# A change to a kernel

A Trainium2 kernel in raw Bass. Each change is traced through the code before it is run; then its result is given, and at the end why.

## The inputs

The reference program's inputs, by name, type and shape:

~~~text
x: float32 [8, 256, 256]
ctx_1024: float32 [8, 120, 256]
mask_BxSxS2_bk1: bool [8, 256, 120]
L0_xattn_Wq: float32 [256, 1024]
L0_xattn_bq: float32 [1024]
L0_xattn_Wk: float32 [256, 1024]
L0_xattn_bk: float32 [1024]
L0_xattn_Wv: float32 [256, 1024]
L0_xattn_bv: float32 [1024]
L0_xattn_Wo: float32 [1024, 256]
L0_xattn_bo: float32 [256]
L0_ffn_Wg: float32 [256, 8]
L0_ffn_W1: float32 [8, 256, 1024]
L0_ffn_b1: float32 [8, 1024]
L0_ffn_W2: float32 [8, 1024, 256]
L0_ffn_b2: float32 [8, 256]
L0_ffn_Ws1: float32 [256, 1024]
L0_ffn_bs1: float32 [1024]
L0_ffn_Ws2: float32 [1024, 256]
L0_ffn_bs2: float32 [256]
~~~

## The kernel

This version passes the check below. Parts that the changes do not touch are left out, as marked.

~~~python
import concourse.bass as bass
from concourse import mybir
from contextlib import ExitStack
F32 = mybir.dt.float32
F32R = mybir.dt.float32r
BF16 = mybir.dt.bfloat16
I32 = mybir.dt.int32
U32 = mybir.dt.uint32
U8 = mybir.dt.uint8
ALU = mybir.AluOpType
ACT = mybir.ActivationFunctionType
AX = mybir.AxisListType
def xattn_moe_kernel(nc, x, ctx_in, mask, wq, bq, wk, bk, wv, bv, wo, bo,
                     wg, w1, b1, w2, b2, ws1, bs1, ws2, bs2, out):
    B, S, C = x.shape
    SK = ctx_in.shape[1]
    HD = wq.shape[1]
    D = 64
    P = 128
    KC = C // P
    PAIRS = HD // P
    TILES = B * S // P
    GB = 2
    G = B // GB
    GT = TILES // G
    QT = S // P
    GW = GT * P
    N = G * PAIRS
# ... lines 29 to 31 left out
    NE = wg.shape[1]
    F = w1.shape[2]
    NF = F // P
    TE = TILES * NE
    NBLK = 2 * TILES + NE - 1
    NOBODY = B * S
    ROW = C + 9
    MASKED = -1e30
    U = 4
    XU = 6
    WCOLS = KC * HD
    HALF = HD // 2
    NBIAS = 3 * PAIRS + NF + NE * NF
    es = ExitStack()
    with es:
        def sem(name):
            return es.enter_context(nc.semaphore(name))
        def sb(name, shape, dt, stack=es):
            return stack.enter_context(nc.sbuf_tensor(name, shape, dt))
# ... lines 51 to 57 stand in the diff
        wq_lo, wq_hi = sb("wq_lo", [P, WCOLS], F32R, w), sb("wq_hi", [P, WCOLS], F32R, w)
        wo_lo, wo_hi = sb("wo_lo", [P, WCOLS], F32R, w), sb("wo_hi", [P, WCOLS], F32R, w)
        w.close()
        wv_raw, _wv = sb("wv_raw", [P, WCOLS], F32), sb("wv_rest", [P, WCOLS], F32)
        wk_raw, _wk = sb("wk_raw", [P, WCOLS], F32), sb("wk_rest", [P, WCOLS], F32)
        wq_raw, w1b1 = sb("wq_raw", [P, WCOLS], F32), sb("w1b1", [P, WCOLS], F32)
        wo_raw, w1b3 = sb("wo_raw", [P, WCOLS], F32), sb("w1b3", [P, WCOLS], F32)
        aT_hi = sb("aT_hi", [P, PAIRS, GW], F32R)
        aT_lo = sb("aT_lo", [P, PAIRS, GW], F32R)
        xT_hi = sb("xT_hi", [P, KC, GW], F32R)
        xT_lo = sb("xT_lo", [P, KC, GW], F32R)
        xg = sb("xg", [P, GT, C], F32)
        bias_t = sb("bias_t", [P, NBIAS], F32)
        brows = sb("brows", [NBIAS, P], F32)
        bo_bc = sb("bo_bc", [P, C], F32)
        bs2_bc = sb("bs2_bc", [P, C], F32)
        padrow = sb("padrow", [P, ROW], F32)
        startsi = sb("startsi", [P, NE], I32)
        ebi = sb("ebi", [P, 2, NBLK], I32)
        lg = sb("lg", [P, TILES, NE], F32)
# ... lines 78 to 86 left out
        epst = sb("epst", [P, GT], F32)
        nmax = sb("nmax", [P, 2, 2, GT], F32)
        ssum = sb("ssum", [P, 2, 2, GT], F32)
        rsum = sb("rsum", [P, 2, 2, GT], F32)
        below = sb("below", [P, P], BF16)
        onesb = sb("onesb", [P, P], BF16)
# ... lines 93 to 98 stand in the diff
        zg_lo = sb("zg_lo", [P, G - 1, KC, GW], F32R, z)
        a = ExitStack()
        ctxb = sb("ctxb", [SK, GB, C], F32, a)
        masku = sb("masku", [P, GT, SK], U8, a)
        maskb = sb("maskb", [P, GT, SK], BF16, a)
        cT_hi = sb("cT_hi", [P, KC, GB * SK], F32R, a)
        cT_lo = sb("cT_lo", [P, KC, GB * SK], F32R, a)
        vals = sb("vals", [SK, GB, HD], F32, a)
        qh = sb("qh", [P, 2, GW], F32, a)
        kh = sb("kh", [P, 2, GB * SK], F32, a)
        pT = sb("pT", [SK, 2, GT, P], F32, a)
# ... lines 110 to 115 stand in the diff
        xsT = sb("xsT", [P, 2, KC, P], F32, zm)
        yb = sb("yb", [P, 2, C], F32, zm)
        yw = sb("yw", [P, 2, C], F32, zm)
# ... lines 119 to 125 stand in the diff
        assign = sb("assign", [P, NE, TILES], BF16, am)
        inc = sb("inc", [P, NE, TILES], F32, am)
        pos = sb("pos", [P, NE, TILES], F32, am)
        falling = sb("falling", [P, NE], F32, am)
        blockno = sb("blockno", [P, NBLK], F32, am)
        cnti = sb("cnti", [P, NE], I32, am)
        blocks = sb("blocks", [P, NE], F32, am)
        ends = sb("ends", [P, NE], F32, am)
        starts = sb("starts", [P, NE], F32, am)
        cmpb = sb("cmpb", [P, NBLK, NE - 1], F32, am)
        ebf = sb("ebf", [P, NBLK], F32, am)
        place = sb("place", [P, 2, TILES], I32, am)
        nop = sb("nop", [P, 1], F32, am)
        am.close()
        zm.close()
        ps = ExitStack()
# ... lines 142 to 144 left out
        bank_s = [pb("bank_s0"), pb("bank_s1")]
        bank_t = [pb("bank_t0"), pb("bank_t1")]
        ps.close()
        bank_d = [bank_q, bank_k, bank_t[0], bank_t[1]]
        bank_h, bank_x, bank_y = bank_s, bank_o, bank_m
        names = """pad padded ve brow_in b_t biased bo_in bq_s xg_in mask_in ctx_in w_hi w_lo w_lo_pool wg_in wg_s bs2_in bs2_s const zeros iot
# ... lines 151 to 157 stand in the diff
        xs_in = [sem(f"xs_in{i}") for i in range(XU)]
        x_v = x.rearrange("b (t p) c -> p (b t) c", p=P)
        m_v = mask.rearrange("b (t p) k -> p (b t) k", p=P)
        ctx_v = ctx_in.rearrange("b k c -> k b c")
        out_f = out.rearrange("b s c -> (b s) c")
        out_v = out.rearrange("b (t p) c -> p (b t) c", p=P)
        rows_v = lambda w: w.rearrange("(k p) n -> p k n", p=P)
        halves = lambda t, h: t[:, :].rearrange("p (k n) -> p k n", k=KC)[:, :, h * HALF:(h + 1) * HALF]
        PIECES = []
        for name, h in (("k", 0), ("q", 0), ("v", 0), ("v", 1), ("q", 1), ("k", 1)):
            src, homes = {"q": (wq, (wq_raw, wq_lo, wq_hi)), "k": (wk, (wk_raw, wk_lo, wk_hi)), "v": (wv, (wv_raw, wv_lo, wv_hi))}[name]
            PIECES.append((rows_v(src)[:, :, h * HALF:(h + 1) * HALF],) + tuple(halves(t, h) for t in homes))
        PIECES.append((rows_v(wo),) + tuple(t[:, :].rearrange("p (k n) -> p k n", n=C) for t in (wo_raw, wo_lo, wo_hi)))
# ... lines 171 to 176 stand in the diff
        b1_all = bias_t[:, 3 * PAIRS + NF:].rearrange("p (e f) -> p e f", e=NE)
        def x_banks(g):
            return bank_q, bank_k if g else bank_o
        def zT(lo, g):
            if g == G - 1:
                return xT_lo if lo else xT_hi
            return (zg_lo if lo else zg_hi)[:, g, :, :]
        def three(o, st, mo, first, last):
            nc.tensor.matmul(o, st(0), mo(0), start=first, stop=False)
            nc.tensor.matmul(o, st(0), mo(1), start=False, stop=False)
            return nc.tensor.matmul(o, st(1), mo(0), start=False, stop=last)
# ... lines 188 to 193 left out
        POOL_LO = NF + NF // 2
# ... lines 195 to 198 left out
                eng.wait_ge(s["h_lo_dve"], n - POOL_LO + 1)
        at_assign, at_exp = [], []
        with nc.Block() as block:
            @block.sync
            def _(sp):
                def load_piece(i):
# ... lines 205 to 211 stand in the diff
                sp.dma_start(xg[:, :, :], x_v[:, 0:GT, :]).then_inc(s["xg_in"], 16)
                sp.dma_start(ctxb[:, :, :], ctx_v[:, 0:GB, :]).then_inc(s["ctx_in"], 16)
                for i in range(2):
                    load_piece(i)
# ... lines 216 to 222 stand in the diff
                    sp.wait_ge(s["xbo"], 2 * g)
# ... lines 224 to 240 stand in the diff
                    e = sp.value_load(ebi[0:1, 0, i:i + 1], min_val=0, max_val=NE - 1)
                    sp.dma_start(w1_home[i], w1[bass.ds(e, 1), :, :].rearrange("a (k p) n -> p (a k) n", p=P)).then_inc(w1_in[i], 16)
                store(1)
                sp.wait_ge(s["hp"], 3 * NF)
                sp.dma_start(b2_bc[:, :, :], b2.rearrange("(a e) c -> a e c", a=1).broadcast_to([P, NE, C])).then_inc(s["b2in"], 16)
                store(2)
# ... lines 247 to 257 stand in the diff
            def _(pool):
                pool.dma_start(bo_bc[:, :], bo.rearrange("(a n) -> a n", a=1).broadcast_to([P, C])).then_inc(s["bo_in"], 16)
                pool.dma_start(bs2_bc[:, :], bs2.rearrange("(a n) -> a n", a=1).broadcast_to([P, C])).then_inc(s["bs2_in"], 16)
                def rsqrt(stat):
                    pool.wait_ge(s["dv_ag"], stat * GT + GT)
                    nc.gpsimd.tensor_tensor(vareps[:, :], mv[:, :, 1], epst[:, :], ALU.add).then_inc(s["ve"], 1)
                    pool.wait_ge(s["ve"], stat + 1)
                    nc.gpsimd.tensor_tensor(rstd[:, :], vareps[:, :], mhalf[:, :], ALU.pow).then_inc(s["dv_rs"], 1)
                def add_row(dst, src, row, done):
                    nc.gpsimd.tensor_tensor(dst, src, row[:, :].rearrange("p (a c) -> p a c", a=1).broadcast_to([P, 2, C]),
# ... lines 268 to 274 left out
                def piece_lo(i, part=slice(None)):
                    pool.wait_ge(s["w_hi"], i + 1 + (part.start or 0) // 2)
                    raw, low, high = (v[:, part, :] for v in PIECES[i][1:])
                    nc.gpsimd.tensor_tensor(low, raw, high.bitcast(F32), ALU.subtract).then_inc(s["w_lo_pool"], 1)
                def scale(n):
                    for h in range(2):
                        pool.wait_ge(s["rc"], 2 * n + h + 1)
# ... lines 282 to 287 stand in the diff
                    nc.gpsimd.tensor_tensor(low[:, q], raw[:, q], high[:, q].bitcast(F32), ALU.subtract).then_inc(s[name + "_lo"], 1)
                nc.gpsimd.memset(mhalf[:, :], -0.5).then_inc(s["zeros"], 1)
                nc.gpsimd.memset(epst[:, :], EPS).then_inc(s["zeros"], 1)
                nc.gpsimd.memset(ident[:, :], 0.0).then_inc(s["zeros"], 1)
                nc.gpsimd.memset(identb[:, :], 0.0).then_inc(s["zeros"], 1)
                pool.wait_ge(s["zeros"], 4)
# ... lines 294 to 305 left out
                nc.gpsimd.iota(iotas[:, NE:NE + TILES], pattern=[[P, TILES]], base=0, channel_multiplier=1).then_inc(s["iot"], 1)
                nc.gpsimd.iota(iotas[:, NE + TILES:], pattern=[[1, NBLK]], base=0, channel_multiplier=0).then_inc(s["iot"], 1)
# ... lines 308 to 310 left out
                nc.gpsimd.memset(padrow[:, :], 0.0).then_inc(s["pad"], 1)
# ... lines 312 to 315 left out
                pool.wait_ge(s["pad"], 1)
                nc.gpsimd.memset(padrow[:, C:C + 1].bitcast(I32), NOBODY).then_inc(s["pad"], 1)
                for n in range(N):
                    g, p = n // PAIRS, n % PAIRS
                    scale(n)
                    if n in (1, 4, 5, 6):
                        c = (1, 4, 5, 6).index(n)
                        piece_lo(6, slice(2 * c, 2 * c + 2))
# ... lines 324 to 327 left out
                    if g + 1 < G and p in (2, 3):
                        pool.wait_ge(s["xg_in"], 16 * (g + 2))
                        add_bo(g + 1, p - 2)
                    if g + 1 < G and p == 4:
                        rsqrt(ln1_stat(g + 1))
                    if g and p in ((5, 6) if g + 1 < G else (3, 4)):
# ... lines 334 to 339 stand in the diff
                def hidden_lo(n):
                    pool.wait_ge(s["h_hi"], n + 1)
                    nc.gpsimd.tensor_tensor(hT_lo[:, n % NF, :], sh[:, n % 2, :], hT_hi[:, n % NF, :].bitcast(F32),
                                            ALU.subtract).then_inc(s["h_lo_pool"], 1)
                hidden_lo(0)
                hidden_lo(1)
# ... lines 346 to 349 left out
                pool.wait_ge(s["placed"], 1)
                pool.wait_ge(s["padded"], 16)
                for t in range(TILES):
                    for c in range(2):
                        nc.gpsimd.indirect_dma_start(
                            out=slots, out_offset=bass.IndirectOffsetOnAxis(ap=place[:, c, t:t + 1].bitcast(U32), axis=0),
                            in_=xrows[:, t, :], in_offset=None).then_inc(s["scat"], 16)
                nc.gpsimd.memset(nop[:, :], 0.0).then_inc(s["nopped"], 1)
                last_token = pool.to_reg(B * S - 1)
                pool.wait_ge(s["outst"], 16 * G)
                for i in range(NBLK):
                    pool.wait_ge(s["yw_s"], i + 1)
                    if i:
                        pool.wait_ge(s["added"], 16 * i)
                    pool.wait_ge(s["nopped"], i + 1)
                    nc.gpsimd.tensor_tensor(nop[:, :], nop[:, :], nop[:, :], ALU.add).then_inc(s["nopped"], 1)
                    nc.gpsimd.indirect_dma_start(
                        out=out_f, out_offset=bass.IndirectOffsetOnAxis(ap=xs[:, i % XU, C:C + 1].bitcast(U32), axis=0),
                        in_=yw[:, i % 2, :], in_offset=None, bounds_check=last_token, oob_is_err=False,
                        compute_op=ALU.add).then_inc(s["added"], 16)
                pool.wait_ge(s["added"], 16 * NBLK)
            @block.vector
            def _(dve):
# ... lines 373 to 380 left out
                def normalize(tile, done, stat, dst, tiles=range(GT)):
                    dve.wait_ge(s["dv_rs"], stat + 1)
                    for t in tiles:
                        nc.vector.tensor_scalar(dst(t), tile(t), mv[:, t, 0:1], rstd[:, t:t + 1],
                                                ALU.subtract, ALU.mult).then_inc(s[done], 1)
                def piece_lo(i):
                    dve.wait_ge(s["w_hi"], i + 1)
                    _, raw, low, high = PIECES[i]
                    nc.vector.tensor_tensor(low, raw, high.bitcast(F32), ALU.subtract).then_inc(s["w_lo"], 1)
# ... lines 390 to 395 left out
                def x_turned(g):
                    for k in range(KC):
                        dve.wait_ge(s["xt_hi"], g * KC + k + 1)
                        nc.vector.tensor_tensor(xT_lo[:, k, :], x_banks(g)[k][:, :], xT_hi[:, k, :].bitcast(F32),
                                                ALU.subtract).then_inc(s["xt_lo"], 1)
                def c_turned(g):
                    dve.wait_ge(s["ct_hi"], g + 1)
                    nc.vector.tensor_tensor(cT_lo[:, :, :].rearrange("p k n -> p (k n)"), bank_m[:, 0:KC * GB * SK],
                                            cT_hi[:, :, :].bitcast(F32).rearrange("p k n -> p (k n)"),
                                            ALU.subtract).then_inc(s["ct_lo"], 1)
                def values(g, h):
                    dve.wait_ge(s["vp"], 4 * g + 2 * h + 2)
# ... lines 408 to 422 left out
                def pt_out(n):
                    for h in range(2):
                        dve.wait_ge(s["tp"], 2 * n + h + 1)
                        if n:
                            dve.wait_ge(s["pv"], n)
                        nc.vector.tensor_copy(pT[:, h, :, :].rearrange("p t q -> p (t q)"), bank_t[h][0:SK, :]).then_inc(s["pt"], 1)
                def a_lo(n):
                    dve.wait_ge(s["a_hi"], n + 1)
                    p = n % PAIRS
                    nc.vector.scalar_tensor_tensor(out=aT_lo[:, p, :], in0=bank_o[:, :], scalar=bqk[:, 2, p:p + 1],
                                                   in1=aT_hi[:, p, :].bitcast(F32), op0=ALU.add, op1=ALU.subtract).then_inc(s["a_lo"], 1)
# ... lines 434 to 439 left out
                def z_lo(g, k, bank):
                    dve.wait_ge(s["z_hi"], g * KC + k + 1)
                    nc.vector.tensor_tensor(zT(1, g)[:, k, :], bank[:, :], zT(0, g)[:, k, :].bitcast(F32), ALU.subtract).then_inc(s["z_lo"], 1)
# ... lines 443 to 446 left out
                def ln2(g):
                    normalize(lambda t: xall[:, g * GT + t, :], "ln2", ln2_stat(g), lambda t: xrows[:, g * GT + t, 0:C])
# ... lines 449 to 452 left out
                normalize(x_tile, "ln1", 0, lambda t: xrows[:, t, 0:C])
# ... lines 454 to 460 left out
                for n in range(N):
# ... lines 462 to 474 left out
                    if 1 <= p < PAIRS - 1 and n + 1 < N:
# ... lines 476 to 491 left out
                    if n == 1:
                        dve.wait_ge(s["wg_in"], 17)
                        nc.vector.tensor_tensor(wg_lo[:, :, :], wg_raw[:, :, :], wg_hi[:, :, :].bitcast(F32), ALU.subtract).then_inc(s["wg_s"], 1)
# ... lines 495 to 515 left out
                a_lo(N - 2)
                pt_out(N - 1)
                a_lo(N - 1)
                steps = [0]
                def link(ins):
                    steps[0] += 1
                    ins.then_inc(s["rdve"], 1)
                    dve.wait_ge(s["rdve"], steps[0])
                def over(v, n):
                    return v.rearrange("p (t a) -> p t a", a=1).broadcast_to([P, v.shape[1], n])
                dve.wait_ge(s["pv"], N)
                dve.wait_ge(s["iot"], 8)
                link(nc.vector.tensor_copy(falling[:, :], iotas[:, 0:NE]))
                link(nc.vector.tensor_copy(xrows[:, :, C].bitcast(I32), iotas[:, NE:NE + TILES]))
                link(nc.vector.tensor_copy(blockno[:, :], iotas[:, NE + TILES:]))
# ... lines 531 to 541 left out
                link(nc.vector.tensor_tensor(rt["d"][:, :, :], lg[:, :, :], over(rm["m"][:, :], NE), ALU.subtract))
                at_exp.append(steps[0])
                dve.wait_ge(s["rexp"], 1)
                link(nc.vector.tensor_reduce(rm["sum"][:, :], rt["p"][:, :, :], AX.X, ALU.add))
                link(nc.vector.reciprocal(rm["rs"][:, :], rm["sum"][:, :]))
                link(nc.vector.tensor_tensor(rt["p"][:, :, :], rt["p"][:, :, :], over(rm["rs"][:, :], NE), ALU.mult))
                fall = falling[:, :].rearrange("p (a e) -> p a e", a=1).broadcast_to([P, TILES, NE])
# ... lines 549 to 564 left out
                link(nc.vector.tensor_tensor(rm["w2"][:, :], rm["m2"][:, :], rm["rden"][:, :], ALU.mult))
                link(nc.vector.tensor_tensor(rt["eq"][:, :, :], rt["oh1"][:, :, :], over(rm["w1"][:, :], NE), ALU.mult))
                link(nc.vector.tensor_tensor(rt["tmp"][:, :, :], rt["oh2"][:, :, :], over(rm["w2"][:, :], NE), ALU.mult))
                link(nc.vector.tensor_tensor(xrows[:, :, C + 1:C + 1 + NE], rt["eq"][:, :, :], rt["tmp"][:, :, :], ALU.add))
                dve.wait_ge(s["rpre"], 1)
                pre = bank_m[:, 0:TE].rearrange("p (e t) -> p e t", t=TILES)
                tot = bank_m[:, TE:2 * TE].rearrange("p (e t) -> p e t", t=TILES)
                flat1 = lambda v: v.rearrange("p e t -> p (e t)")
                link(nc.vector.tensor_tensor_scan(flat1(inc[:, :, :]), flat1(reset[:, :, :]), bank_m[:, TE:2 * TE], 0.0, ALU.mult, ALU.add))
                link(nc.vector.tensor_scalar(cnti[:, :], inc[:, :, TILES - 1], float(P - 1), None, ALU.add))
# ... lines 575 to 577 left out
                link(nc.vector.tensor_tensor(starts[:, :], ends[:, :], blocks[:, :], ALU.subtract))
                link(nc.vector.tensor_tensor(pos[:, :, :], inc[:, :, :], tot, ALU.subtract))
                link(nc.vector.tensor_tensor(pos[:, :, :], pos[:, :, :], pre, ALU.add))
                link(nc.vector.scalar_tensor_tensor(out=pos[:, :, :], in0=over(starts[:, :], TILES), scalar=float(P),
# ... lines 582 to 587 left out
                nc.vector.tensor_copy(startsi[:, :], starts[:, :]).then_inc(s["placed"], 1)
                link(nc.vector.tensor_tensor(cmpb[:, :, :], over(blockno[:, :], NE - 1),
                                             starts[:, 1:NE].rearrange("p (a e) -> p a e", a=1).broadcast_to([P, NBLK, NE - 1]), ALU.is_ge))
                link(nc.vector.tensor_reduce(ebf[:, :], cmpb[:, :, :], AX.X, ALU.add))
                link(nc.vector.tensor_copy(ebi[:, 0, :], ebf[:, :]))
                dve.wait_ge(s["placed"], 1)
                nc.vector.tensor_scalar(ebi[:, 1, :], ebi[:, 0, :], 1, None, ALU.bitwise_and).then_inc(s["ebready"], 1)
                def shared_sum(g):
                    for t in range(GT):
                        dve.wait_ge(s["yp"], GT * g + t + 1)
# ... lines 598 to 600 left out
                        nc.vector.scalar_tensor_tensor(out=xa, in0=bank_d[t][:, 0:C], scalar=SHARED, in1=xa,
                                                       op0=ALU.mult, op1=ALU.add).then_inc(s["ysum"], 1)
                for g in range(G):
                    for f in range(NF):
                        n = g * NF + f
                        if n >= POOL_LO:
                            dve.wait_ge(s["h_hi"], n + 1)
                            nc.vector.tensor_tensor(hT_lo[:, f, :], sh[:, n % 2, :], hT_hi[:, f, :].bitcast(F32),
                                                    ALU.subtract).then_inc(s["h_lo_dve"], 1)
                        if g and f == (3 if g == 1 else 1):
                            shared_sum(g - 1)
                shared_sum(G - 1)
# ... lines 613 to 623 stand in the diff
                                            ALU.add).then_inc(s["yadd"], 1)
                    if i >= 2:
                        dve.wait_ge(s["added"], 16 * (i - 1))
                    dve.wait_ge(s["yadd"], i + 1)
# ... lines 628 to 634 stand in the diff
                row = 0
                for v in (bq, bk, bv, bs1):
                    r = v.rearrange("(a p) -> a p", p=P)
                    act.dma_start(brows[row:row + r.shape[0], :], r).then_inc(s["brow_in"], 16)
                    row += r.shape[0]
                act.dma_start(brows[row:, :], b1.rearrange("e (f p) -> (e f) p", p=P)).then_inc(s["brow_in"], 16)
                act.dma_start(wg_raw[:, :, :], wg.rearrange("(k p) n -> p k n", p=P)).then_inc(s["wg_in"], 16)
                def piece_hi(i, part=slice(None)):
                    act.wait_ge(wraw_in[i], 16)
                    nc.scalar.activation(PIECES[i][3][:, part, :], PIECES[i][1][:, part, :], ACT.Copy).then_inc(s["w_hi"], 1)
                def x_turned(g):
                    for k in range(KC):
                        act.wait_ge(s["xt"], g * KC + k + 1)
                        nc.scalar.activation(xT_hi[:, k, :], x_banks(g)[k][:, :], ACT.Copy).then_inc(s["xt_hi"], 1)
                def c_turned(g):
                    act.wait_ge(s["ct"], g + 1)
                    nc.scalar.activation(cT_hi[:, :, :], bank_m[:, 0:KC * GB * SK], ACT.Copy).then_inc(s["ct_hi"], 1)
                def values(g, h):
                    act.wait_ge(s["vp"], 4 * g + 2 * h + 1)
                    nc.scalar.activation(vals[:, 0, h * 512:(h + 1) * 512], (bank_m, bank_t[0])[h][0:SK, :], ACT.Copy).then_inc(s["v_act"], 1)
# ... lines 655 to 660 left out
                def exps(n):
                    for h in range(2):
# ... lines 663 to 665 left out
                        for t in range(GT):
                            st = (slice(None), n % 2, h, slice(t, t + 1))
                            last = nc.scalar.activation(pr[:, n % 2, h, t, :], bank_s[h][:, t * SK:(t + 1) * SK], ACT.Exp,
                                                        bias=nmax[st], accum_out=ssum[st])
                        last.then_inc(s["ex"], 1)
                def a_hi(n):
                    act.wait_ge(s["pv"], n + 1)
# ... lines 673 to 678 stand in the diff
                    nc.scalar.activation(lg[:, g * GT:(g + 1) * GT, :], bank_m[:, 0:GT * NE], ACT.Copy).then_inc(s["lgc"], 1)
                def shared_hi(name, raw, high, c):
                    act.wait_ge(s[name + "_in"], 16)
                    q = slice(c * 512, (c + 1) * 512)
                    nc.scalar.activation(high[:, q], raw[:, q], ACT.Copy).then_inc(s[name + "_hi"], 1)
                c_turned(0)
# ... lines 685 to 688 left out
                nc.scalar.activation(bias_t[:, :], bank_s[1][:, 0:NBIAS], ACT.Copy).then_inc(s["biased"], 1)
# ... lines 690 to 693 left out
                for n in range(N):
# ... lines 695 to 707 left out
                    if n == 0:
# ... lines 709 to 712 left out
                        nc.scalar.activation(wg_hi[:, :, :], wg_raw[:, :, :], ACT.Copy).then_inc(s["wg_in"], 1)
                    if n in (1, 4, 5, 6):
                        c = (1, 4, 5, 6).index(n)
                        piece_hi(6, slice(2 * c, 2 * c + 2))
# ... lines 717 to 723 left out
                    if g + 1 == G and 2 <= p < 6:
                        shared_hi("ws1", wv_raw, wv_hi, p - 2)
                a_hi(N - 2)
                logits_out(G - 2)
                a_hi(N - 1)
                for c in range(4):
                    shared_hi("ws2", wk_raw, wk_hi, c)
                for n in range(G * NF):
                    f = n % NF
# ... lines 733 to 737 left out
                    nc.scalar.activation(hT_hi[:, f, :], sh[:, n % 2, :], ACT.Copy).then_inc(s["h_hi"], 1)
# ... lines 739 to 741 left out
                    if n == NF - 1:
                        act.wait_ge(s["rdve"], at_exp[0])
                        nc.scalar.activation(rt["p"][:, :, :], rt["d"][:, :, :], ACT.Exp).then_inc(s["rexp"], 1)
                act.wait_ge(s["ebready"], 1)
                def load(i):
                    if i >= XU:
                        act.wait_ge(s["added"], 16 * (i - XU + 1))
                    act.dma_start(xs[:, i % XU, :], slots[i * P:(i + 1) * P, :]).then_inc(xs_in[i % XU], 16)
                    e = act.value_load(ebi[0:1, 0, i:i + 1], min_val=0, max_val=NE - 1)
                    act.dma_start(w1_home[i % U], w1[bass.ds(e, 1), :, :].rearrange("a (k p) n -> p (a k) n", p=P)).then_inc(w1_in[i % U], 16)
                def silu(i):
                    act.wait_ge(s["b1_c"], i + 1)
                    for h in range(2):
                        act.wait_ge(s["g1"], 2 * i + h + 1)
                        for c in range(NF // 2):
                            f = h * NF // 2 + c
# ... lines 758 to 763 stand in the diff
                rows_t(0)
                silu(0)
                rows_t(1)
                for i in range(NBLK):
                    if i + 1 < NBLK:
                        silu(i + 1)
                    if i + 2 < NBLK:
                        rows_t(i + 2)
                    if i + 3 < NBLK:
                        load(i + 3)
            @block.tensor
            def _(pe):
                def turn_rows(g):
# ... lines 777 to 780 left out
                    for k in range(KC):
                        for t in range(GT):
                            src = xg[:, t, k * P:(k + 1) * P] if g else xrows[:, t, k * P:(k + 1) * P]
                            last = nc.tensor.transpose(x_banks(g)[k][:, t * P:(t + 1) * P], src, ident[:, :])
                        last.then_inc(s["xt"], 1)
                def turn_context(g):
# ... lines 787 to 789 left out
                    for k in range(KC):
                        for b in range(GB):
                            o = (k * GB + b) * SK
                            last = nc.tensor.transpose(bank_m[:, o:o + SK], ctxb[:, b, k * P:(k + 1) * P], ident[0:SK, 0:SK])
                    last.then_inc(s["ct"], 1)
# ... lines 795 to 797 left out
                def project_values(g, h, b):
# ... lines 799 to 804 left out
                    for k in range(KC):
                        last = three((bank_m if g or b == 0 else bank_o, bank_t[b])[h][0:SK, :],
                                     lambda lo: (cT_lo if lo else cT_hi)[:, k, b * SK:(b + 1) * SK],
                                     lambda lo: cols(wv_lo if lo else wv_hi, HD)[:, k, h * 512:(h + 1) * 512], k == 0, k == KC - 1)
                    last.then_inc(s["vp"], 1)
                def query(n):
# ... lines 811 to 817 left out
                    for k in range(KC):
                        if p == 0:
                            pe.wait_ge(s["xt_lo"], g * KC + k + 1)
                        last = three(bank_q[:, :], lambda lo: cols(wq_lo if lo else wq_hi, HD)[:, k, p * P:(p + 1) * P],
                                     lambda lo: (xT_lo if lo else xT_hi)[:, k, :], k == 0, k == KC - 1)
                    last.then_inc(s["qk_q"], 1)
                def key(n):
# ... lines 825 to 833 left out
                    for k in range(KC):
                        last = three(bank_k[:, 0:GB * SK], lambda lo: cols(wk_lo if lo else wk_hi, HD)[:, k, p * P:(p + 1) * P],
                                     lambda lo: (cT_lo if lo else cT_hi)[:, k, :], k == 0, k == KC - 1)
                    last.then_inc(s["qk_k"], 1)
# ... lines 838 to 840 left out
                def scores(n):
# ... lines 842 to 849 left out
                    for t in range(GT):
                        b = t // QT
                        for h in range(2):
                            r = slice(h * D, (h + 1) * D)
                            last = nc.tensor.matmul(bank_s[h][:, t * SK:(t + 1) * SK], qh[r, n % 2, t * P:(t + 1) * P],
                                                    kh[r, n % 2, b * SK:(b + 1) * SK], start=False, stop=t == GT - 1)
                    last.then_inc(s["sc"], 1)
                def transposes(n):
                    for h in range(2):
# ... lines 859 to 863 left out
                        for t in range(GT):
                            last = nc.tensor.transpose(bank_t[h][0:SK, t * P:(t + 1) * P], pr[:, n % 2, h, t, :], ident[:, :])
                        last.then_inc(s["tp"], 1)
                def attend(n):
# ... lines 868 to 876 left out
                    for b in range(GB):
                        for h in range(2):
                            c = (2 * p + h) * D
                            last = nc.tensor.matmul(bank_o[h * D:(h + 1) * D, b * S:(b + 1) * S], vals[:, b, c:c + D],
                                                    pT[:, h, b * QT:(b + 1) * QT, :], start=True, stop=True)
                    last.then_inc(s["pv"], 1)
                def project_out(g):
# ... lines 884 to 888 left out
                    for h in range(2):
                        for t in range(2):
                            for p in range(PAIRS):
                                if h == 0 and t == 0:
                                    pe.wait_ge(s["a_lo"], g * PAIRS + p + 1)
                                q = slice((2 * h + t) * P, (2 * h + t + 1) * P)
                                last = three((bank_m, bank_o)[h][:, t * C:(t + 1) * C], lambda lo: (aT_lo if lo else aT_hi)[:, p, q],
                                             lambda lo: cols(wo_lo if lo else wo_hi, C)[:, p, :], p == 0, p == PAIRS - 1)
                        last.then_inc(s["wo_d"], 1)
                def z_turn(g, k, bank):
# ... lines 899 to 901 left out
                    for t in range(GT):
                        last = nc.tensor.transpose(bank[:, t * P:(t + 1) * P], xrows[:, g * GT + t, k * P:(k + 1) * P], ident[:, :])
                    last.then_inc(s["ztp"], 1)
                def logits(g):
                    pe.wait_ge(s["z_lo"], g * KC + KC)
                    pe.wait_ge(s["wg_s"], 1)
                    for t in range(GT):
                        for k in range(KC):
                            last = three(bank_m[:, t * NE:(t + 1) * NE], lambda lo: zT(lo, g)[:, k, t * P:(t + 1) * P],
                                         lambda lo: (wg_lo if lo else wg_hi)[:, k, :], k == 0, k == KC - 1)
                    last.then_inc(s["lgt"], 1)
# ... lines 913 to 921 left out
                for n in range(N):
# ... lines 923 to 955 left out
                transposes(N - 1)
                attend(N - 1)
                project_out(G - 1)
                def up(n):
                    g, f = n // NF, n % NF
                    if n >= 2:
                        pe.wait_ge(s["silu"], n - 1)
                    else:
                        pe.wait_ge(s["ex"], 2 * N)
                        pe.wait_ge(s["ws1_lo"], 4)
                    for k in range(KC):
                        last = three(bank_s[n % 2][:, :], lambda lo: cols(wv_lo if lo else wv_hi, F)[:, k, f * P:(f + 1) * P],
                                     lambda lo: zT(lo, g)[:, k, :], k == 0, k == KC - 1)
                    last.then_inc(s["hp"], 1)
                def down(g):
                    if g == 0:
                        pe.wait_ge(s["ws2_lo"], 4)
                        pe.wait_ge(s["z_lo"], G * KC)
                        pe.wait_ge(s["pt"], 2 * N)
                    for f in range(NF):
                        wait_h_lo(pe, g * NF + f)
                        for t in range(GT):
                            if g and f == 0:
                                pe.wait_ge(s["ysum"], GT * (g - 1) + t + 1)
                            last = three(bank_d[t][:, 0:C], lambda lo: (hT_lo if lo else hT_hi)[:, f, t * P:(t + 1) * P],
                                         lambda lo: cols(wk_lo if lo else wk_hi, C)[:, f, :], f == 0, f == NF - 1)
                            if f == NF - 1:
                                last.then_inc(s["yp"], 1)
                def prefix():
                    pe.wait_ge(s["iot"], 8)
                    pe.wait_ge(s["rdve"], at_assign[0])
                    a_ = assign[:, :, :].rearrange("p e t -> p (e t)")
                    nc.tensor.matmul(bank_m[:, 0:TE], below[:, :], a_, start=True, stop=True)
                    nc.tensor.matmul(bank_m[:, TE:2 * TE], onesb[:, :], a_, start=True, stop=True).then_inc(s["rpre"], 1)
                for n in range(G * NF):
# ... lines 991 to 993 left out
                            z_turn(G - 1, k, (bank_q, bank_k)[k])
                    if n == 5:
                        pe.wait_ge(s["x2"], 2 * G)
                        logits(G - 1)
                    if n == NF + 1:
                        prefix()
# ... lines 1000 to 1006 stand in the diff
                        pe.wait_ge(s["xsT_c"], i)
                    for k in range(KC):
                        last = nc.tensor.transpose(bank_x[:, k * P:(k + 1) * P], xs[:, i % XU, k * P:(k + 1) * P], ident[:, :])
                    last.then_inc(s["xsT_p"], 1)
                def expert_up(i):
                    pe.wait_ge(w1_in[i % U], 16 * (i // U + 1))
                    pe.wait_ge(s["xsT_c"], i + 1)
                    for h in range(2):
                        if i:
                            pe.wait_ge(s["hsilu"], 2 * i)
                        else:
                            pe.wait_ge(s["silu"], G * NF)
                        for c in range(NF // 2):
                            f = h * NF // 2 + c
                            for k in range(KC):
                                last = nc.tensor.matmul(bank_h[h][:, c * P:(c + 1) * P], w1_home[i % U][:, k, f * P:(f + 1) * P],
                                                        xsT[:, i % 2, k, :], start=k == 0, stop=k == KC - 1)
                        last.then_inc(s["g1"], 1)
# ... lines 1025 to 1039 stand in the diff
                rows_t(1)
                for i in range(NBLK):
                    if i + 1 < NBLK:
                        expert_up(i + 1)
                    if i + 2 < NBLK:
                        rows_t(i + 2)
# ... lines 1046 to 1048 left out
def kernel(**inputs):
# ... lines 1050 to 1055 left out
    for name in _INS:
        a = _np.ascontiguousarray(inputs[name])
        arrays[f"in_{name}"] = a
        args.append(nc.dram_tensor(f"in_{name}", a.shape, _mybir.dt.from_np(a.dtype), kind="ExternalInput").ap())
    shape = inputs['x'].shape
    out = nc.dram_tensor("out_dram", shape, _mybir.dt.float32, kind="ExternalOutput").ap()
# ... lines 1062 to 1064 left out
~~~

## The check

Each version is built for the chip and then run in the instruction-level simulator with its race detector on. The run must end, and the outputs must be finite and agree with the reference within bounds. A version can fail by a data race, a semaphore race, a deadlock, NaN or inf, wrong values, a read of memory that it has not written, or a refusal by the build. The simulator fills memory that was never written with NaN and refuses most reads of bytes that still belong to an earlier tile.

## Change 1, to the kernel above

~~~diff
--- before.py
+++ after.py
@@ -51,7 +51,12 @@
         ident = sb("ident", [P, P], F32)
         identb = sb("identb", [P, P], BF16)
         xall = sb("xall", [P, TILES, C], F32)
-        xrows = sb("xrows", [P, TILES, ROW], F32)
+        r = ExitStack()
+        xrows = sb("xrows", [P, TILES, ROW], F32, r)
+        r.close()
+        hh_hi = sb("hh_hi", [P, 2, NF, P], F32R)
+        hh_lo = sb("hh_lo", [P, 2, NF, P], F32R)
+        _xr = sb("xrows_rest", [P, TILES * ROW - 4 * NF * P], F32)
         w = ExitStack()
         wv_lo, wv_hi = sb("wv_lo", [P, WCOLS], F32R, w), sb("wv_hi", [P, WCOLS], F32R, w)
         wk_lo, wk_hi = sb("wk_lo", [P, WCOLS], F32R, w), sb("wk_hi", [P, WCOLS], F32R, w)
@@ -93,6 +98,11 @@
         iotas = sb("iotas", [P, NE + TILES + NBLK], I32)
         ones8 = sb("ones8", [P, NE], F32)
         reset = sb("reset", [P, NE, TILES], F32)
+        CW = 512
+        NPIECES = NE * NF * C // CW
+        W2_AT = [{0: 0, 1: 0, 4: 0, 5: 0, 6: 0, 12: 2, 20: 2, 26: 2}.get(n, 0 if n > 27 else 2 if n % PAIRS in (0, 7) else 1) for n in range(N)]
+        assert sum(W2_AT) == NPIECES
+        w2s = nc.dram_tensor("w2s", (2 * NE * P, NF * C), F32, kind="Internal").ap()
         slots = nc.dram_tensor("slots", (NBLK * P, ROW), F32, kind="Internal").ap()
         z = ExitStack()
         zg_hi = sb("zg_hi", [P, G - 1, KC, GW], F32R, z)
@@ -110,6 +120,10 @@
         pr = sb("pr", [P, 2, 2, GT, SK], F32, a)
         a.close()
         z.close()
+        zs = ExitStack()
+        zs_front = sb("zs_front", [P, (2 * (G - 1) - 1) * KC * GW], F32, zs)
+        praw = sb("praw", [P, 2, CW], F32, zs)
+        zs.close()
         zm = ExitStack()
         hbT = sb("hbT", [P, 2, NF, P], F32, zm)
         b2_bc = sb("b2_bc", [P, NE, C], F32, zm)
@@ -119,7 +133,6 @@
         b1_col = sb("b1_col", [P, 2, NF], F32, zm)
         zrest = sb("zrest", [P, 2 * (G - 1) * KC * GW - 2 * NF * P - NE * C - 2 * KC * P - 4 * C - 2 * NF], F32, zm)
         am = ExitStack()
-        we2 = sb("we2", [P, 2, NF, C], F32, am)
         xs = sb("xs", [P, XU, ROW], F32, am)
         rt = {n: sb("rt_" + n, [P, TILES, NE], F32, am) for n in ("d", "p", "eq", "oh1", "oh2", "p2", "tmp")}
         rm = {n: sb("rm_" + n, [P, TILES], F32, am) for n in ("m", "sum", "rs", "m1", "t1", "m2", "t2", "den", "rden", "w1", "w2", "p1", "p2")}
@@ -151,7 +164,7 @@
                    ln1 xbo xt ct xt_hi xt_lo ct_hi ct_lo vp v_act v_dve mb qk_q qk_k q_s k_s
                    sc mx ex rc nrm tp pt pv a_hi a_lo wo_d x2 ln2 dv_st dv_ag dv_rs
                    ztp z_hi z_lo lgt lgc xb2 ws1_in ws2_in ws1_hi ws1_lo ws2_hi ws2_lo hp silu h_hi h_lo_pool h_lo_dve yp ysum outst
-                   rexp rdve rpre scat placed ebready b2in we_in we_ready xsT_p xsT_c g1 b1_c hsilu g2 yadd yw_s added nopped""".split()
+                   rexp rdve rpre scat placed ebready b2in we_in we_ready xsT_p xsT_c g1 b1_c hsilu hh_hi_s hh_lo_s p_in0 p_in1 p_hi p_lo p_hi_out p_lo_out g2 yadd yw_s added nopped""".split()
         s = {n: sem(n) for n in names}
         wraw_in = [sem(f"wraw_in{i}") for i in range(7)]
         w1_in = [sem(f"w1_in{i}") for i in range(U)]
@@ -171,6 +184,10 @@
         cols = lambda t, n: t[:, :].rearrange("p (k n) -> p k n", n=n)
         w1_home = [t[:, :].rearrange("p (k f) -> p k f", k=KC) for t in (wq_raw, w1b1, wo_raw, w1b3)]
         hT_hi, hT_lo = aT_hi, aT_lo
+        w2_hi, w2_lo = (v[:, :, :].rearrange("p a n -> p (a n)").rearrange("p (r f c) -> p r f c", r=2, f=NF) for v in (aT_hi, aT_lo))
+        ph, pl = zg_hi[:, G - 2, :, :], zg_lo[:, G - 2, :, :]
+        NP = NF * C // CW
+        w2_cols = lambda half, c: w2s[(half * NE + c // NP) * P:(half * NE + c // NP + 1) * P, c % NP * CW:(c % NP + 1) * CW]
         sh = xg[:, :, :].rearrange("p t c -> p (t c)").rearrange("p (r n) -> p r n", r=2)
         bqk = bias_t[:, 0:3 * PAIRS].rearrange("p (i a) -> p i a", i=3)
         bs1c = bias_t[:, 3 * PAIRS:3 * PAIRS + NF]
@@ -205,7 +222,20 @@
                     src, raw, _, _ = PIECES[i]
                     sp.dma_start(raw, src).then_inc(wraw_in[i], 16)
                 def load_expert(e):
-                    sp.dma_start(we2[:, e % 2, :, :], w2[e].rearrange("(k p) n -> p k n", p=P)).then_inc(s["we_in"], 16)
+                    for half, home in enumerate((w2_hi, w2_lo)):
+                        sp.dma_start(home[:, e % 2, :, :].bitcast(F32), w2s[(half * NE + e) * P:(half * NE + e + 1) * P, :]
+                                     .rearrange("p (f c) -> p f c", f=NF)).then_inc(s["we_in"], 16)
+                def load_raw(c):
+                    if c >= 2:
+                        sp.wait_ge(s["p_lo_out"], 16 * (c - 1))
+                    q = CW // C * (c % NP)
+                    sp.dma_start(praw[:, c % 2, :].rearrange("p (k n) -> p k n", n=C),
+                                 w2[c // NP].rearrange("(k p) n -> p k n", p=P)[:, q:q + CW // C, :]).then_inc(s[("p_in0", "p_in1")[c % 2]], 16)
+                def store_halves(c):
+                    sp.wait_ge(s["p_hi"], c + 1)
+                    sp.dma_start(w2_cols(0, c), ph[:, c % 2, :].bitcast(F32)).then_inc(s["p_hi_out"], 16)
+                    sp.wait_ge(s["p_lo"], c + 1)
+                    sp.dma_start(w2_cols(1, c), pl[:, c % 2, :].bitcast(F32)).then_inc(s["p_lo_out"], 16)
                 def store(g):
                     sp.wait_ge(s["ysum"], GT * (g + 1))
                     sp.dma_start(out_v[:, g * GT:(g + 1) * GT, :], xall[:, g * GT:(g + 1) * GT, :]).then_inc(s["outst"], 16)
@@ -216,7 +246,7 @@
                 sp.dma_start(masku[:, :, :], m_v[:, 0:GT, :]).then_inc(s["mask_in"], 16)
                 for i in range(2, 7):
                     load_piece(i)
-                for g in range(1, G):
+                def next_group(g):
                     sp.wait_ge(s["mb"], g)
                     sp.dma_start(masku[:, :, :], m_v[:, g * GT:(g + 1) * GT, :]).then_inc(s["mask_in"], 16)
                     sp.wait_ge(s["xt"], g * KC)
@@ -224,17 +254,23 @@
                     sp.dma_start(xg[:, :, :], x_v[:, g * GT:(g + 1) * GT, :]).then_inc(s["xg_in"], 16)
                     sp.wait_ge(s["ct"], g)
                     sp.dma_start(ctxb[:, :, :], ctx_v[:, g * GB:(g + 1) * GB, :]).then_inc(s["ctx_in"], 16)
-                    if g == 1:
-                        sp.wait_ge(s["pad"], 2)
-                        sp.dma_start(slots.rearrange("(b p) n -> p b n", p=P), padrow[:, :].rearrange("p (a n) -> p a n", a=1)
-                                     .broadcast_to([P, NBLK, ROW])).then_inc(s["padded"], 16)
+                next_group(1)
+                for c in range(2):
+                    load_raw(c)
+                sp.wait_ge(s["pad"], 2)
+                sp.dma_start(slots.rearrange("(b p) n -> p b n", p=P), padrow[:, :].rearrange("p (a n) -> p a n", a=1)
+                             .broadcast_to([P, NBLK, ROW])).then_inc(s["padded"], 16)
+                for n in range(N):
+                    for c in range(sum(W2_AT[:n]), sum(W2_AT[:n + 1])):
+                        store_halves(c)
+                        if c + 2 < NPIECES:
+                            load_raw(c + 2)
+                    if n % PAIRS == PAIRS - 1 and n // PAIRS + 2 < G:
+                        next_group(n // PAIRS + 2)
                 sp.wait_ge(s["vp"], 4 * G)
                 sp.dma_start(cols(wv_raw, F), rows_v(ws1)).then_inc(s["ws1_in"], 16)
                 sp.wait_ge(s["qk_k"], N)
                 sp.dma_start(cols(wk_raw, C), rows_v(ws2)).then_inc(s["ws2_in"], 16)
-                sp.wait_ge(s["pv"], N)
-                for e in range(2):
-                    load_expert(e)
                 store(0)
                 sp.wait_ge(s["ebready"], 1)
                 for i in range(3):
@@ -247,11 +283,17 @@
                 sp.wait_ge(s["scat"], 2 * TILES * 16)
                 for i in range(3):
                     sp.dma_start(xs[:, i, :], slots[i * P:(i + 1) * P, :]).then_inc(xs_in[i], 16)
+                sp.wait_ge(s["yp"], G * GT)
+                sp.wait_ge(s["p_hi_out"], 16 * NPIECES)
+                sp.wait_ge(s["p_lo_out"], 16 * NPIECES)
+                for e in range(2):
+                    load_expert(e)
                 store(3)
-                for e in range(2, NE):
-                    sp.wait_ge(s["g2"], 1 + sp.value_load(startsi[0:1, e - 1:e], min_val=0, max_val=NBLK))
-                    load_expert(e)
-                    sp.wait_ge(s["we_in"], 16 * (e + 1))
+                for e in range(NE):
+                    if e >= 2:
+                        sp.wait_ge(s["g2"], 1 + sp.value_load(startsi[0:1, e - 1:e], min_val=0, max_val=NBLK))
+                        load_expert(e)
+                    sp.wait_ge(s["we_in"], 32 * (e + 1))
                     sp.sem_inc(s["we_ready"], 1)
                 sp.wait_ge(s["outst"], 16 * G)
             @block.gpsimd
@@ -282,6 +324,13 @@
                         pt = pr[:, n % 2, h, :, :]
                         nc.gpsimd.tensor_tensor(pt, pt, rsum[:, n % 2, h, :].rearrange("p (t a) -> p t a", a=1).broadcast_to([P, GT, SK]),
                                                 ALU.mult).then_inc(s["nrm"], 1)
+                def split_piece(c):
+                    pool.wait_ge(s[("p_in0", "p_in1")[c % 2]], 16 * (c // 2 + 1))
+                    if c >= 2:
+                        pool.wait_ge(s["p_hi_out"], 16 * (c - 1))
+                    nc.gpsimd.tensor_copy(ph[:, c % 2, :], praw[:, c % 2, :]).then_inc(s["p_hi"], 1)
+                    pool.wait_ge(s["p_hi"], c + 1)
+                    nc.gpsimd.tensor_tensor(pl[:, c % 2, :], praw[:, c % 2, :], ph[:, c % 2, :].bitcast(F32), ALU.subtract).then_inc(s["p_lo"], 1)
                 def shared_lo(name, raw, low, high, c):
                     pool.wait_ge(s[name + "_hi"], c + 1)
                     q = slice(c * 512, (c + 1) * 512)
@@ -334,6 +383,8 @@
                         add_bs2(g - 1, p - (5 if g + 1 < G else 3))
                     if g + 1 == G and 2 <= p < 6:
                         shared_lo("ws1", wv_raw, wv_lo, wv_hi, p - 2)
+                    for c in range(sum(W2_AT[:n]), sum(W2_AT[:n + 1])):
+                        split_piece(c)
                 for c in range(4):
                     shared_lo("ws2", wk_raw, wk_lo, wk_hi, c)
                 rsqrt(ln2_stat(G - 1))
@@ -613,11 +664,20 @@
                 def bias(i):
                     e = dve.value_load(ebi[0:1, 0, i:i + 1], min_val=0, max_val=NE - 1)
                     nc.vector.tensor_copy(b1_col[:, i % 2, :], b1_all[:, bass.ds(e, 1), :].rearrange("p a f -> p (a f)")).then_inc(s["b1_c"], 1)
+                def inner_lo(i):
+                    for h in range(2):
+                        q = slice(h * NF // 2, (h + 1) * NF // 2)
+                        dve.wait_ge(s["hh_hi_s"], 2 * i + h + 1)
+                        nc.vector.tensor_tensor(hh_lo[:, i % 2, q, :], hbT[:, i % 2, q, :], hh_hi[:, i % 2, q, :].bitcast(F32),
+                                                ALU.subtract).then_inc(s["hh_lo_s"], 1)
                 dve.wait_ge(s["ebready"], 1)
                 bias(0)
                 bias(1)
+                inner_lo(0)
                 dve.wait_ge(s["b2in"], 16)
                 for i in range(NBLK):
+                    if i + 1 < NBLK:
+                        inner_lo(i + 1)
                     e = dve.value_load(ebi[0:1, 0, i:i + 1], min_val=0, max_val=NE - 1)
                     dve.wait_ge(s["g2"], i + 1)
                     nc.vector.tensor_tensor(yb[:, i % 2, :], bank_y[:, 0:C], b2_bc[:, bass.ds(e, 1), :].rearrange("p a c -> p (a c)"),
@@ -628,7 +688,6 @@
                     nc.vector.tensor_scalar(yw[:, i % 2, :], yb[:, i % 2, :], xs[:, i % XU, bass.ds(e + (C + 1), 1)], None,
                                             ALU.mult).then_inc(s["yw_s"], 1)
                     if i + 2 < NBLK:
-                        dve.wait_ge(s["hsilu"], 2 * (i + 1))
                         bias(i + 2)
             @block.scalar
             def _(act):
@@ -673,6 +732,9 @@
                     nc.scalar.activation(aT_hi[:, n % PAIRS, :], bank_o[:, :], ACT.Identity, bias=bqk[:, 2, n % PAIRS:n % PAIRS + 1]).then_inc(s["a_hi"], 1)
                 def z_hi(g, k, bank):
                     act.wait_ge(s["ztp"], g * KC + k + 1)
+                    if g == G - 2:
+                        act.wait_ge(s["p_hi_out"], 16 * NPIECES)
+                        act.wait_ge(s["p_lo_out"], 16 * NPIECES)
                     nc.scalar.activation(zT(0, g)[:, k, :], bank[:, :], ACT.Copy).then_inc(s["z_hi"], 1)
                 def logits_out(g):
                     act.wait_ge(s["lgt"], g + 1)
@@ -758,6 +820,9 @@
                             last = nc.scalar.activation(hbT[:, i % 2, f, :], bank_h[h][:, c * P:(c + 1) * P], ACT.Silu,
                                                         bias=b1_col[:, i % 2, f:f + 1])
                         last.then_inc(s["hsilu"], 1)
+                        act.wait_ge(s["hsilu"], 2 * i + h + 1)
+                        q = slice(h * NF // 2, (h + 1) * NF // 2)
+                        nc.scalar.activation(hh_hi[:, i % 2, q, :], hbT[:, i % 2, q, :], ACT.Copy).then_inc(s["hh_hi_s"], 1)
                 def rows_t(i):
                     act.wait_ge(s["xsT_p"], i + 1)
                     nc.scalar.activation(xsT[:, i % 2, :, :], bank_x[:, 0:KC * P], ACT.Copy).then_inc(s["xsT_c"], 1)
@@ -1000,7 +1065,6 @@
                     if n % NF == NF - 1:
                         down(n // NF)
                 pe.wait_ge(s["ebready"], 1)
-                pe.sem_inc(s["we_ready"], 2)
                 def rows_t(i):
                     pe.wait_ge(xs_in[i % XU], 16 * (i // XU + 1))
                     if i:
@@ -1025,15 +1089,13 @@
                 def expert_down(i):
                     e = pe.value_load(ebi[0:1, 0, i:i + 1], min_val=0, max_val=NE - 1)
                     slot = pe.value_load(ebi[0:1, 1, i:i + 1], min_val=0, max_val=1)
-                    pe.wait_ge(s["hsilu"], 2 * (i + 1))
-                    if i == 0:
-                        pe.wait_ge(s["we_in"], 32)
+                    pe.wait_ge(s["hh_lo_s"], 2 * (i + 1))
                     pe.wait_ge(s["we_ready"], e + 1)
                     if i:
                         pe.wait_ge(s["yadd"], i)
                     for f in range(NF):
-                        last = nc.tensor.matmul(bank_y[:, 0:C], hbT[:, i % 2, f, :], we2[:, bass.ds(slot, 1), f, :].rearrange("p a c -> p (a c)"),
-                                                start=f == 0, stop=f == NF - 1)
+                        last = three(bank_y[:, 0:C], lambda lo: (hh_lo if lo else hh_hi)[:, i % 2, f, :],
+                                     lambda lo: (w2_lo if lo else w2_hi)[:, bass.ds(slot, 1), f, :].rearrange("p a c -> p (a c)"), f == 0, f == NF - 1)
                     last.then_inc(s["g2"], 1)
                 rows_t(0)
                 expert_up(0)
~~~

### Trace

1. Hunks in order.
   - `xrows` goes on stack `r`, which is closed. `hh_hi`, `hh_lo` and `_xr` are then allocated over it.
   - `W2_AT`, `NPIECES` and the DRAM tensor `w2s` are added.
   - `zs_front` and `praw` overlay the `zg` region. `we2` is removed.
   - New semaphores: hh_hi_s, hh_lo_s, p_in0/1, p_hi, p_lo, p_hi_out, p_lo_out.
   - Views `w2_hi`/`w2_lo` lie over aT; `ph`/`pl` lie over group G-2 of zg.
   - SP: `load_expert` becomes two DMAs, `load_raw` and `store_halves` are new, `next_group` is moved into a loop, and the we_in waits change.
   - Pool: `split_piece`. DVE: `inner_lo`, with one hsilu wait removed. ACT: waits in `z_hi`, and an hh_hi copy after silu.
   - PE: `sem_inc(we_ready, 2)` and the we_in wait are removed, and expert_down uses `three`.

2. Constants. x_banks has two banks, so KC=2 and C=256. HD=1024 gives PAIRS=8. ROW=C+9 with columns C+1..C+NE gives NE=8. GT=4, and store(0..3) gives G=4, TILES=16, N=32. `cols(wv_raw, F)` gives F=1024, NF=8, NBLK=39. NPIECES = 8·8·256/512 = 32 and NP=4. W2_AT by group: 4 (n=2, 3, 7), 11, 11, and 2+1+2+1=6 for n=24..27. The sum is 32, so the assert holds.

3. Sizes. xrows has 16·265 = 4240 floats. hh_hi and hh_lo take 2048 each and `_xr` takes 144, so the overlay is exact. aT is 4096 floats, equal to 2·8·256. zg totals 6144; zs_front is 5·1024 = 5120, so praw occupies 5120..6143. That is exactly `zg_lo[:, 2]`, which is `pl`.

4. Does praw sharing bytes with `pl` break the split? `tensor_tensor(pl[:, c % 2, :], praw[:, c % 2, :], ph…)` works in place, element on element at the same addresses. The earlier copy to `ph` is awaited by `pool.wait_ge(s["p_hi"], c + 1)`. load_raw(c) refills only after the lo store of c-2. The in-place use is sound.

5. p_lo_out on SP. After store_halves(0), load_raw(2) waits for 16; only one lo store has been issued. After store_halves(1), load_raw(3) waits for 32; exactly two have been issued. In the middle, load_raw(15) waits for 224 after 14 stores (0..13). Every such wait takes the full count, so nothing else can meet it. The last is load_raw(31), at 480.

6. p_in0/p_in1. Pieces 0 and 1 are both in flight, on separate semaphores. Piece 2 is issued after piece 0's lo store, which followed Pool's wait on p_in0. Closed by the alternation.

7. p_hi_out on Pool: `pool.wait_ge(s["p_hi_out"], 16 * (c - 1))` before rewriting ph[c%2]. For c=2 it needs the hi store of piece 0, value 16. SP order is hi(0), lo(0), wait p_lo_out 16, load_raw(2), then hi(1) once p_hi is 2. Pool had finished piece 1 before reaching split_piece(2), so hi(1) may already be in flight while Pool waits. SP never waits on p_hi_out in this loop. Hence 16 can be made of increments from hi(0) and hi(1). Does lo(0)'s full count prove hi(0) landed? The Trainium skill says an increment lands after earlier writes of the same SDMA engine, and both 128-partition copies use all 16. On silicon that argument covers this shape, but it is no wait on this semaphore. It remains a suspect.

8. z_hi for g=2 waits both outs at 512, the total of all 32 stores, so zg[2] is free by then. Where that call sits in ACT's loop is in omitted lines; W2_AT ends at n=27.

9. SP ordering and deadlock. next_group(2) now comes after the stores of n=7 and waits mb 2, xt 4, xbo 4. add_bo(1) runs on Pool at n=2, 3. Pool needs xg_in 48 at n=10. No printed cycle.

10. hh over xrows. ACT writes hh_hi(0) after g1, which follows xs_in, whose loads follow `sp.wait_ge(s["scat"], 2 * TILES * 16)`. All scatter reads are finished then, and the z_turn reads precede on PE. Closed.

11. Expert loop. inner_lo(i+1) needs silu(i+1), which needs bias(i+1) (already made) and expert_up(i+1), issued before expert_down(i) if the omitted PE line keeps that order. The removed `hsilu` wait before bias(i+2) is covered, because inner_lo(i+1) waits hh_hi_s 2i+4, set after silu(i+1), itself after silu(i). hbT reuse at i+2 follows g1, after expert_down(i) waited hh_lo_s 2(i+1).

12. w2_hi over hT: SP waits `yp` G·GT = 16, so all down matmuls are finished. w2s is read after both outs reach 512. The `.bitcast(F32)` keeps the HWDGE copies from casting; the Trainium skill does not say whether float32r operands written by a DMA are refused.

13. we_in. Before store(3), `for e in range(2): load_expert(e)` issues four DMAs, each +16 on we_in, total 64, with no wait between them. Then at e=0: `sp.wait_ge(s["we_in"], 32 * (e + 1))` waits for 32, and `sp.sem_inc(s["we_ready"], 1)` lets PE read slot 0. Can 32 be reached without expert 0's two copies? Yes: any mix of the four reaches it, for instance 10 + 8 + 8 + 6. The Trainium skill on DMA states that completion is not FIFO per issuing engine, and that two DMAs in flight sharing one semaphore can satisfy a wait before the first has landed.

14. Is something else ordering them? store(3) waits only ysum, which no load raises. The removed code let PE wait `we_in` 32 for both 16-increments, the full total, and only then proceed; later experts were awaited one at a time. The new e=0 wait is a partial count. From e=2 on (load, then wait 96 with 96 issued) it is full again. At e=1, 64 is full as well.

15. Weighing. Layout, counts, overlays and expert pipelining hold. Two waits take a partial count on a semaphore with several DMAs outstanding: p_hi_out at Pool, met first from piece 2, and we_in at e=0, which is present on every run. The code elsewhere gives each in-flight buffer its own semaphore (wraw_in, w1_in, xs_in, p_in0/1). The forecast is a semaphore race, which would be reported ahead of any stale read of w2_hi or overwrite of ph.

Verdict before the run: it fails with a semaphore race (chance of passing: 17 in 100).

### Result

The version deadlocked.

~~~text
DeadlockException: Deadlock detected!
simulate(): machine quiescent with 35 timeline(s) still parked — deadlock:
  core 0 I-1867: parked on SemWait { wait: SyncWait { sync_type: semaphore, id: 139, ant_name: Some("ex"), wait_mode: sem_ge_imm, wait_value: Some(55), wait_reg: None }, receive_overhead_ns: 7 }
  core 0 I-262: parked on SemWait { wait: SyncWait { sync_type: semaphore, id: 191, ant_name: Some("p_hi"), wait_mode: sem_ge_imm, wait_value: Some(30), wait_reg: None }, receive_overhead_ns: 0 }
  core 0 I-4569: parked on SemWait { wait: SyncWait { sync_type: semaphore, id: 159, ant_name: Some("ws1_in"), wait_mode: sem_ge_imm, wait_value: Some(16), wait_reg: None }, receive_overhead_ns: 8 }
  core 0 I-790: parked on SemWait { wait: SyncWait { sync_type: semaphore, id: 161, ant_name: Some("ws1_hi"), wait_mode: sem_ge_imm, wait_value: Some(1), wait_reg: None }, receive_overhead_ns: 35 }
  core 0 I-8020: parked on SemWait { wait: SyncWait { sync_type: semaphore, id: 135, ant_name: Some("q_s"), wait_mode: sem_ge_imm, wait_value: Some(29), wait_reg: None }, receive_overhead_ns: 29 }
[cut]
~~~

## Trying a fix

The printed lines form a cycle; the list is cut. `p_hi` 30 is SP in `store_halves(29)`, `ws1_hi` 1 is Pool in `shared_lo`, and `ws1_in` 16 is ACT in `shared_hi`. `W2_AT` places 26 pieces before n=24, then 2, 1, 2, 1, so piece 29 belongs to n=26. There (p=2) Pool runs `shared_lo` before `split_piece(29)`, while SP issues ws1 only after every store. The change's SP loop of stores, placed ahead of that load, sets it off. The load must precede n=26's stores; moving Pool's split alone leaves piece 31 behind the same wait. The ws2 load is safe, being used after all splits. Behind this, step 13's partial `we_in` wait is a real race, so expert 1's load moves behind expert 0's full count.

~~~diff
--- before.py
+++ after.py
@@ -262,4 +262,7 @@
                              .broadcast_to([P, NBLK, ROW])).then_inc(s["padded"], 16)
                 for n in range(N):
+                    if n == N - PAIRS + 2:
+                        sp.wait_ge(s["vp"], 4 * G)
+                        sp.dma_start(cols(wv_raw, F), rows_v(ws1)).then_inc(s["ws1_in"], 16)
                     for c in range(sum(W2_AT[:n]), sum(W2_AT[:n + 1])):
                         store_halves(c)
@@ -268,6 +271,4 @@
                     if n % PAIRS == PAIRS - 1 and n // PAIRS + 2 < G:
                         next_group(n // PAIRS + 2)
-                sp.wait_ge(s["vp"], 4 * G)
-                sp.dma_start(cols(wv_raw, F), rows_v(ws1)).then_inc(s["ws1_in"], 16)
                 sp.wait_ge(s["qk_k"], N)
                 sp.dma_start(cols(wk_raw, C), rows_v(ws2)).then_inc(s["ws2_in"], 16)
@@ -287,10 +288,10 @@
                 sp.wait_ge(s["p_hi_out"], 16 * NPIECES)
                 sp.wait_ge(s["p_lo_out"], 16 * NPIECES)
-                for e in range(2):
-                    load_expert(e)
+                load_expert(0)
                 store(3)
                 for e in range(NE):
                     if e >= 2:
                         sp.wait_ge(s["g2"], 1 + sp.value_load(startsi[0:1, e - 1:e], min_val=0, max_val=NBLK))
+                    if e:
                         load_expert(e)
                     sp.wait_ge(s["we_in"], 32 * (e + 1))
~~~

SP now issues ws1 after piece 28 and before waiting for piece 29, so ACT can raise `ws1_hi` and Pool can go on to pieces 29 to 31. The `vp` wait of 16 likely needs only group 3's value projections, before that point. Each `we_in` wait now counts every copy issued. The risks are the left-out place of `z_hi` for group 2, if it precedes piece 31, and step 7's `p_hi_out` wait. A pass is somewhat likelier than not. Chance of passing: 66 in 100.

The patched version passed the check.

The run confirms that the deadlock is cured; the patched version was not run on a chip. The place at n=26 follows from `W2_AT` and from the order on Pool and ACT, so a change to any of these must be checked against it. The `vp` forecast rested on left-out lines and came out right. The `we_in` hunk, not tested alone, gives up the overlap of the first two expert loads; one semaphore per slot would keep it.

## Why change 1 failed

The deciding rule comes from the code: each engine runs its own stream in order, and here each waits on an increment that stands behind another's wait. In the kernel before the change, the `ws1` load followed the per-group loads, the pad store and a `vp` wait, none of which waits on a split piece. A chip would hang as well: these are real semaphore waits that nothing can satisfy (not run).

The trace in hindsight. Step 9 failed. It tested `next_group` and closed with "No printed cycle", without asking what stood after the new store loop on SP.

Step 15 then forecast a race and weighed no hang at all. SP never reaches the expert loads in the failing run.

Step 13's partial `we_in` count stands by the DMA rule on shared semaphores, though no run showed it; the patched version no longer has it.

Step 7 was wrong that 16 can be made of increments from hi(0) and hi(1), and step 15's forecast leaned on it. Pool first waits for piece c's `p_in0` or `p_in1`. That load follows a full `p_lo_out` count, and lo(c-2) follows hi(c-2) on the same 16 engines, so the strongly ordered increment covers hi(c-2). SP also issues hi(c-1) only after that count, so its increments come after those that Pool's wait counts. The patched version keeps this wait.

To carry over. When a new loop that waits on other engines is put into an engine's stream, check every instruction that now stands behind it: does the engine feeding the loop need one of those, directly or through another engine, before it can make the increment the loop awaits?
